# A change to a kernel

A Trainium2 kernel in raw Bass. Each change is traced through the code before it is run; then its result is given, and at the end why.

## The inputs

From the reference program:

~~~python
kernel_name = 'mk_seq_postln_d1_jaxref_r4_567ec6'
~~~

The reference program's inputs, by name, type and shape:

~~~text
L0_attn_x: float32 [16, 512, 256]
L0_attn_in_proj_w: float32 [1024, 256]
L0_attn_conv_w: float32 [512, 1, 4]
L0_attn_conv_b: float32 [512]
L0_attn_x_proj_w: float32 [48, 512]
L0_attn_dt_proj_w: float32 [512, 16]
L0_attn_dt_proj_b: float32 [512]
L0_attn_A_log: float32 [512, 16]
L0_attn_D: float32 [512]
L0_attn_out_proj_w: float32 [256, 512]
L0_attn_conv_b_w: float32 [512, 1, 4]
L0_attn_conv_b_b: float32 [512]
L0_attn_x_proj_b_w: float32 [48, 512]
L0_attn_dt_proj_b_w: float32 [512, 16]
L0_attn_dt_proj_b_b: float32 [512]
L0_attn_A_b_log: float32 [512, 16]
L0_attn_D_b: float32 [512]
L0_ffn_norm_g: float32 [256]
L0_ffn_norm_b: float32 [256]
L0_ffn_slot_g: float32 [256]
L0_ffn_slot_b: float32 [256]
L0_ffn_scale: float32 [1]
L0_ffn_slot_embeds: float32 [16, 64, 256]
L0_ffn_Wg: float32 [16, 256, 512]
L0_ffn_bg: float32 [16, 512]
L0_ffn_Wu: float32 [16, 256, 512]
L0_ffn_bu: float32 [16, 512]
L0_ffn_Wd: float32 [16, 512, 256]
L0_ffn_bd: float32 [16, 256]
~~~

## The kernel

This version passes the check below. Parts that the changes do not touch are left out, as marked.

~~~python
from contextlib import ExitStack
import math
import concourse.bass as bass
from concourse import mybir
F32 = mybir.dt.float32
I32 = mybir.dt.int32
ALU = mybir.AluOpType
ACT = mybir.ActivationFunctionType
AX_X = mybir.AxisListType.X
P = 128
LN_EPS = 1e-5
SCAN_EPS = 1e-12
HALF_NEG_LN_EPS = -0.5 * math.log(SCAN_EPS)
def halves(t):
    return t.rearrange("p a b -> p (a b)")
def make_identity(eng, ident, done):
    eng.memset(ident[:], 0.0).then_inc(done, 1)
    eng.wait_ge(done, 1)
    eng.affine_select(out=ident[:], in_=ident[:], compare_op=ALU.not_equal, fill=1.0, base=0,
                      pattern=[[-1, P]], channel_multiplier=1).then_inc(done, 1)
NORM_STEPS = 2 + 3 + 3 * 3 + 1
def norm_step(dve, k, link, src, dst, stats, mv, rstd, tmp, done):
    rows = src.shape[1]
    var = mv[:, :, 1]
    if k == 0:
        for t in range(rows):
            ins = dve.bn_stats(stats[:, t], src[:, t])
        link(ins)
    elif k == 1:
        dve.memset(tmp[:], 0.0)
        for t in range(rows):
            ins = dve.bn_aggr(mv[:, t], stats[:, t])
        link(ins)
    elif k == 2:
        link(dve.tensor_scalar(var, var, LN_EPS, None, ALU.add))
    elif k == 3:
        link(dve.tensor_scalar(tmp[:].bitcast(I32), var.bitcast(I32), 1, None, ALU.arith_shift_right))
    elif k == 4:
        link(dve.tensor_scalar(rstd[:].bitcast(I32), tmp[:].bitcast(I32), -1.0, float(0x5F3759DF), ALU.mult, ALU.add))
    elif k < NORM_STEPS - 1:
        if (k - 5) % 3 == 0:
            link(dve.scalar_tensor_tensor(out=tmp[:], in0=rstd[:], scalar=-0.5, in1=rstd[:], op0=ALU.mult, op1=ALU.mult))
        elif (k - 5) % 3 == 1:
            link(dve.tensor_tensor(tmp[:], tmp[:], var, ALU.mult))
        else:
            link(dve.scalar_tensor_tensor(out=rstd[:], in0=tmp[:], scalar=1.5, in1=rstd[:], op0=ALU.add, op1=ALU.mult))
    else:
        for t in range(rows):
            ins = dve.tensor_scalar(dst[:, t], src[:, t], mv[:, t, 0:1], rstd[:, t:t + 1], ALU.subtract, ALU.mult)
        ins.then_inc(done, 1)
NORM_LINKS = NORM_STEPS - 1
def norm_steps(dve, link, src, dst, stats, mv, rstd, tmp, done):
    for k in range(NORM_STEPS):
# ... lines 54 to 75 stand in the diff
EPILOGUE = ("out", "xnT", "rows", "cols", "rowsT", "colsT", "slots")
def sequence_stage(nc, xT, x, in_wT, conv_w, conv_b, x_wT, dt_wT, dt_b, A_log, D, out_wT,
                   slot_e, slot_g, slot_b, scale, norm_g, norm_b, bc_scr, x1_scr, pT_scr, rinv_scr, sT_scr):
    B, L, DM = x.shape
    DI = in_wT.shape[1] // 2
    NDIR, R, _ = dt_wT.shape
    N = A_log.shape[-1]
    KC = conv_w.shape[-1]
    KM, KI, LT = DM // P, DI // P, L // P
    S = slot_e.shape[0]
    E = sT_scr.shape[0]
    SE = S // E
    ST = S // P
    HS = 512
    PAD = KC - 1
    PAIRS = KI // 2
    SEG = 2 * N
    TILES = NDIR * PAIRS * SEG
    assert L == 512 and KI == 4 and KM == 2 and LT == 4 and S == 2 * HS and N == 16
    TABLE = timetable()
# ... lines 96 to 102 stand in the diff
    RING = [i % 3 for i in range(TILES // 2)]
    RING[-1] = 1
    def slots_at(t, kinds):
        return [s for s in range(SLOTS) if tile_of[s] == t and TABLE[s][0] in kinds]
    def chunk_of(t):
        return (t // SEG) % PAIRS * 2 + t % 2
    def dir_of(t):
        return t // (PAIRS * SEG)
    def state_of(t):
        return t % SEG // 2
    with ExitStack() as ctx:
        def sb(name, shape):
            return ctx.enter_context(nc.sbuf_tensor(name, shape, F32))
        def sem(name):
            return ctx.enter_context(nc.semaphore(name))
        y_ps = ctx.enter_context(nc.psum_tensor("y_ps", [P, 2, 512], F32))
        e_ps = ctx.enter_context(nc.psum_tensor("e_ps", [P, 2, 512], F32))
        f_ps = ctx.enter_context(nc.psum_tensor("f_ps", [P, 2, 512], F32))
        side = ctx.enter_context(nc.psum_tensor("side", [P, 2, 512], F32))
        w_in = sb("w_in", [P, KM, 2 * DI])
        w_conv = sb("w_conv", [P, NDIR, KI, KC])
        b_conv_half = sb("b_conv_half", [P, NDIR, KI])
        w_x = sb("w_x", [P, NDIR, KI, R + 2 * N])
        w_dt = sb("w_dt", [R, NDIR, DI])
        b_dt = sb("b_dt", [P, NDIR, KI])
        d_skip = sb("d_skip", [P, NDIR, KI])
        w_out = sb("w_out", [P, KI, DM])
        a_neg = sb("a_neg", [P, NDIR, KI, N])
        a_neg_half = sb("a_neg_half", [P, NDIR, KI, N])
        guard_bias = sb("guard_bias", [P, 1])
        one = sb("one", [P, 1])
        ident = sb("ident", [P, P])
        conv_diag = sb("conv_diag", [P, NDIR, KI, KC, P])
        d_diag = sb("d_diag", [P, NDIR, KI, P])
        seT = sb("seT", [P, KM, S])
        g_col, b_col = sb("g_col", [P, KM]), sb("b_col", [P, KM])
        xT_t = sb("xT_t", [P, KM, L])
        u = [sb(f"u{d}", [P, KI, PAD + L]) for d in range(NDIR)]
        xf_pad = u[1]
        res_gate = sb("res_gate", [P, KI, L])
        xdbl = sb("xdbl", [R + 2 * N, L])
        dt = [sb(f"dt{d}", [P, KI, L]) for d in range(NDIR)]
# ... lines 145 to 149 left out
        x1 = sb("x1", [P, LT, DM])
        xn = sb("xn", [P, LT, DM])
        xnT = sb("xnT", [P, KM, L])
        stats, mv = sb("stats", [P, LT, 6]), sb("mv", [P, LT, 2])
        rstd, tmp = sb("rstd", [P, LT]), sb("tmp", [P, LT])
        se = dt[0][:].rearrange("p a (b c) -> p (a b) c", c=DM)
        sg_bc, sb_bc = xn[:, 0], xn[:, 1]
        row_max, row_sum, row_inv = sb("row_max", [P, LT]), sb("row_sum", [P, LT]), sb("row_inv", [P, LT])
# ... lines 158 to 162 left out
        v_ring = sb("v_ring", [P, VR, L])
# ... lines 164 to 183 left out
        v_even, v_odd, v_used = sem("v_even"), sem("v_odd"), sem("v_used")
        y_evac, y_summed, yg_done = sem("y_evac"), sem("y_summed"), sem("yg_done")
# ... lines 186 to 197 left out
        class At:
# ... lines 199 to 210 left out
            def freed(self, s, more=1):
                if self.mode == "loop":
                    return self.half0 + ((len(PRO) + s) // 2 + more + CR)
                return (self.done(s) - 1) // 2 + more + CR
# ... lines 215 to 220 left out
        def _(sp):
# ... lines 222 to 232 left out
            sp.dma_start(x1[:], x[0].rearrange("(t p) d -> p t d", p=P)).then_inc(x_loaded, 16)
            def go():
                sp.sem_inc(sp_steps, 1)
            def store_bc(at, d):
                s = TABLE.index(("x0", 0) if d == 0 else ("x1", 0))
# ... lines 238 to 241 left out
            def load(at, i, c):
                d, n = i // (PAIRS * N), i % N
                ring, loaded = ((b_ring, b_loaded), (c_ring, c_loaded))[c]
                last = max(j for j in range(i - TILES // 2, i) if RING[j % (TILES // 2)] == RING[i])
                if c == 0:
                    sp.wait_ge(g_done, at.b * TILES + (2 * last + 2 + CR))
                else:
                    sp.wait_ge(v_even, at.b * (TILES // 2) + (last + 1 + CR))
                    sp.wait_ge(v_odd, at.b * (TILES // 2) + (last + 1 + CR))
# ... lines 251 to 255 left out
            def store_rowT(at, i):
                row = bass.ds(at.seq(1), 1)
                s = TABLE.index(("rowsT", i))
# ... lines 259 to 263 left out
            def store_sT(at, i):
                s = TABLE.index(("slots", i))
# ... lines 266 to 271 left out
            def store_x1(at):
                sp.wait_ge(x1_done, at.seq(1) + (1 + CR))
                go()
                sp.dma_start(x1_scr[bass.ds(at.seq(1), 1)].rearrange("o (t p) d -> p (o t) d", p=P), x1[:]).then_inc(x1_stored, 16)
            def store_rinv(at):
                sp.wait_ge(rinv_done, at.seq(1) + (1 + CR))
# ... lines 278 to 285 left out
            def side_stores(at, t):
                for s in slots_at(t, ("x0", "x1", "rowsT", "slots", "xnT")):
                    kind, i = TABLE[s]
                    if kind == "x0":
                        store_bc(at, 0)
                    if kind == "x1":
# ... lines 292 to 298 left out
            def steps(at, load_next_x):
                load(at, 0, 0)
                for i in range(TILES // 2):
                    if i + 1 < TILES // 2:
# ... lines 303 to 307 left out
                    if i == 24:
                        sp.wait_ge(xn_normed, at.b + (1 + CR))
                        sp.wait_ge(x1_stored, (at.b + 2) * 16)
                        go()
                        sp.dma_start(x1[:], x[bass.ds(at.b, 1)].rearrange("o (t p) d -> p (o t) d", p=P)).then_inc(x_loaded, 16)
# ... lines 313 to 316 left out
                for t in range(TILES - 10, TILES):
# ... lines 318 to 325 left out
            with sp.Fori(B, B + 1, 1) as b:
                at = At("epi", b, sp)
                at.seq = lambda d: b
                for s in EPI:
                    kind, i = TABLE[s]
# ... lines 331 to 337 left out
            sp.wait_ge(x1_stored, (B + 2) * 16)
            sp.wait_ge(rinv_stored, (B + 2) * 16)
            sp.wait_ge(bc_stored, (2 * B + 1) * 16)
            for q in range(2):
                sp.wait_ge(rowT_stored[q], ((B + 1) * 4 + 1) * 16)
                sp.wait_ge(sT_stored[q], ((B + 1) * 4 + 1) * KM * 16)
        @block.gpsimd
        def _(pool):
            make_identity(pool, ident, ident_done)
            pool.sem_inc(v_odd, CR)
            pool.sem_inc(g_done, CR)
            def dtu_of_pair(at, s, chunks):
                kind, c = TABLE[s]
                d = int(kind[-1])
                pool.wait_ge(dt_done, at.seq(d) * 4 + (d * PAIRS + c // 2 + 1))
                for q in chunks:
                    pool.tensor_tensor(dtu[d][:, q], dt[d][:, q], u[d][:, q, PAD:], ALU.mult).then_inc(dtu_done, 1)
            pro = At("pro", None, pool)
            for s in PRO:
                if TABLE[s] in (("dt0", 1), ("dt0", 3)):
                    dtu_of_pair(pro, s, (TABLE[s][1] - 1, TABLE[s][1]))
            with pool.Fori(0, B, 1) as b:
                at = At("loop", b, pool)
                t0 = pool.snap(b * TILES)
                t0_half = pool.snap(b * (TILES // 2))
                def inputs(t):
                    d, c, i = dir_of(t), chunk_of(t), t // 2
                    if t % (TILES // NDIR) == 0:
                        pool.wait_ge(dtu_done, b * 8 + (d + 1) * KI)
                    k = RING[i]
                    loaded = (b_loaded if t % 2 == 0 else c_loaded)[k]
                    pool.wait_ge(loaded, b * (RING.count(k) * 16) + (RING[:i].count(k) + 1) * 16)
                    pool.wait_ge(scan_done, t0 + (t - 3 + CR))
                    pool.tensor_tensor(g_ring[:, t % 4], dtu[d][:, c], b_ring[:, k], ALU.mult).then_inc(g_done, 1)
                inputs(0)
                inputs(1)
                for t in range(TILES):
                    if t + 2 < TILES:
                        inputs(t + 2)
                    if t % 2 == 1:
# ... lines 378 to 387 stand in the diff
            act.activation(a_neg[:], a_neg[:], ACT.Exp).then_inc(a_exp_done, 1)
            for k in range(KM):
                for h in range(2):
                    act.wait_ge(seT_ps, k * 2 + h + 1)
                    act.activation(seT[:, k, h * HS:(h + 1) * HS], side[:, h], ACT.Copy).then_inc(seT_done, 1)
            act.wait_ge(const_done, 1)
            def side_step(at, s, lag):
# ... lines 395 to 401 stand in the diff
                    elif kind == "res":
                        act.activation(res_gate[:, i], src, ACT.Copy, scale=0.5)
                        act.activation(res_tanh[:, i], src, ACT.Tanh, scale=0.5).then_inc(free, 1)
                    elif kind in ("conv0", "conv1"):
                        bias = b_conv_half[:, d, i:i + 1]
                        act.activation(u[d][:, i, PAD:], src, ACT.Identity, scale=0.5, bias=bias)
                        act.activation(conv_tanh[d][:, i], src, ACT.Tanh, scale=0.5, bias=bias).then_inc(free, 1)
                    elif kind in ("x0", "x1"):
                        if at.mode == "loop":
                            act.wait_ge(bc_stored, at.b * 32 + (2 - d) * 16)
                        act.activation(xdbl[0:R + N], src[0:R + N], ACT.Copy)
                        c_rows = src[R + N:R + 2 * N]
                        act.activation(xdbl[R + N:R + 2 * N], c_rows if d == 0 else c_rows[:, ::-1], ACT.Copy,
                                       scale=0.5).then_inc(free, 1)
                    elif kind in ("dt0", "dt1"):
                        bias = b_dt[:, d, i:i + 1]
                        if d == 1:
                            act.wait_ge(gate_done, at.seq(1) * KI + (i + 1))
                        act.activation(dt[d][:, i], src, ACT.Identity, bias=bias)
                        act.activation(sp_exp[d][:, i], src, ACT.Abs, bias=bias).then_inc(free, 1)
                    elif kind == "xnT":
                        act.activation(xnT[:, i], src, ACT.Identity, scale=g_col[:, i:i + 1],
                                       bias=b_col[:, i:i + 1]).then_inc(free, 1)
                    elif kind == "rows":
                        act.activation(row_t[:, i % 2 * HS:(i % 2 + 1) * HS], src, ACT.Copy).then_inc(free, 1)
                    elif kind == "rowsT":
                        act.wait_ge(rowT_stored[i % 2], at.seq(1) * 64 + (i // 2 + 1) * 16)
                        act.activation(rowT_ring[:, i % 2], src, ACT.Copy).then_inc(free, 1)
                    elif kind == "colsT":
                        act.activation(dispT_ring[:, i % 2], src, ACT.Copy).then_inc(free, 1)
                    elif kind == "slots":
                        act.wait_ge(sT_stored[i % 2], at.seq(1) * (64 * KM) + (i // 2 + 1) * (16 * KM))
                        for k in range(KM):
                            ins = act.activation(sT_ring[:, i % 2, k], src[:, k * P:(k + 1) * P], ACT.Identity,
                                                 scale=g_col[:, k:k + 1], bias=b_col[:, k:k + 1])
# ... lines 437 to 460 stand in the diff
                t0 = act.snap(b * TILES)
                t0_half = act.snap(b * (TILES // 2))
                seq4 = act.snap(b * 4)
                def decay(t):
                    d, c, n = dir_of(t), chunk_of(t), state_of(t)
                    if t % (TILES // NDIR) == 0:
                        act.wait_ge(dt_done, seq4 + (d + 1) * PAIRS)
                    act.wait_ge(scan_done, t0 + (t - 1 + CR))
                    act.activation(e_ps[:, t % 2], dt[d][:, c], ACT.Exp, scale=a_neg[:, d, c, n:n + 1])
                decay(0)
                for t in range(TILES):
                    d, c, n = dir_of(t), chunk_of(t), state_of(t)
                    if t + 1 < TILES:
                        decay(t + 1)
                    if t % (TILES // NDIR) == 0:
                        act.wait_ge(rsum_done, b * 8 + (d + 1) * KI)
                    if t % 2 == 0:
                        act.wait_ge(v_even, t0_half + (t // 2 + CR))
                    else:
                        act.wait_ge(z_done, t0 + (t - 1 + CR))
                    act.activation(f_ps[:, t % 2], rsum[d][:, c], ACT.Tanh,
                                   scale=a_neg_half[:, d, c, n:n + 1], bias=guard_bias[:]).then_inc(f_ready, 1)
                    for s in range(SLOTS):
# ... lines 484 to 490 stand in the diff
            dve.memset(guard_bias[:], HALF_NEG_LN_EPS)
            dve.memset(one[:], 1.0)
            for pad in u:
                dve.memset(pad[:, :, 0:PAD], 0.0)
            dve.memset(yg[:], 0.0)
            dve.memset(res_gate[:], 0.0)
            dve.memset(y_ps[:], 0.0).then_inc(init_done, 1)
            for sem_, n in ((side_free[0], CR), (side_free[1], CR), (scan_done, CR), (z_done, CR), (v_even, CR),
                            (x1_done, CR), (xn_normed, CR), (rinv_done, CR)):
                dve.sem_inc(sem_, n)
            dve.wait_ge(init_done, 1)
            dve.wait_ge(w_loaded, 16 * NW)
            dve.wait_ge(ident_done, 2)
            links = [0]
            def link(ins):
                links[0] += 1
                ins.then_inc(chain, 1)
                dve.wait_ge(chain, links[0])
            norm_steps(dve, link, se, se, se_stats, se_mv, se_rstd, se_tmp, se_normed)
            dve.wait_ge(se_normed, 1)
            for t in range(ST):
                ins = dve.tensor_tensor(se[:, t], se[:, t], sg_bc, ALU.mult)
            link(ins)
            for t in range(ST):
                ins = dve.tensor_tensor(se[:, t], se[:, t], sb_bc, ALU.add)
            link(ins)
            dve.tensor_scalar(se, se, scale_bc, None, ALU.mult).then_inc(se_done, 1)
            LINKS0 = links[0]
            dve.tensor_scalar(b_conv_half[:], b_conv_half[:], 0.5, None, ALU.mult)
            for d in range(NDIR):
                for c in range(KI):
                    dve.tensor_scalar(d_diag[:, d, c], ident[:], d_skip[:, d, c:c + 1], None, ALU.mult)
                    for k in range(KC):
                        dve.tensor_scalar(conv_diag[:, d, c, k], ident[:], w_conv[:, d, c, k:k + 1], None, ALU.mult)
            dve.wait_ge(a_exp_done, 1)
            dve.tensor_scalar(a_neg_half[:], a_neg[:], -0.5, None, ALU.mult).then_inc(init_done, 1)
            dve.wait_ge(init_done, 2)
            dve.tensor_scalar(a_neg[:], a_neg[:], -1.0, None, ALU.mult).then_inc(const_done, 1)
            dve.wait_ge(const_done, 1)
# ... lines 530 to 545 stand in the diff
                                             in1=u[d][:, i, PAD:], op0=ALU.add, op1=ALU.mult).then_inc(u_done[d], 1)
                if kind in ("dt0", "dt1"):
                    d = int(kind[-1])
# ... lines 549 to 573 stand in the diff
                        if d == 0:
                            out, data = out[:, ::-1], data[:, ::-1]
# ... lines 576 to 597 stand in the diff
            def norm_part(at, k):
                before = at.seq(1) * (2 * NORM_LINKS) + LINKS0
                if k == 0:
                    s = TABLE.index(("out", LT - 1))
                    dve.wait_ge(side_free[at.bank(s)], at.freed(s))
                elif k == NORM_STEPS:
                    dve.wait_ge(x1_done, at.seq(1) + (1 + CR))
                else:
                    dve.wait_ge(chain, before + (k if k < NORM_STEPS else k - 1))
                norm_step(dve, k % NORM_STEPS, lambda ins: ins.then_inc(chain, 1),
                          x1, x1 if k < NORM_STEPS else xn, stats, mv, rstd, tmp, x1_done if k < NORM_STEPS else xn_normed)
            def y_out(at, part):
                pair = slice(0, 2) if part in (1, 3) else slice(2, 4)
                if part in (1, 2):
                    dve.tensor_copy(yg[:, pair], y_ps[:]).then_inc(y_evac, 1)
                else:
                    dve.tensor_tensor(yg[:, pair], y_ps[:], yg[:, pair], ALU.add).then_inc(y_evac, 1)
            def y_gate(at, part):
                pair = slice(0, 2) if part == 3 else slice(2, 4)
                dve.wait_ge(y_evac, at.seq(1) * 4 + (part + 1))
# ... lines 618 to 624 stand in the diff
                t0 = dve.snap(b * TILES)
                def norms(t, j):
                    k = (t - NORM_TILE) * 2 + j
                    if 0 <= k < 2 * NORM_STEPS:
                        norm_part(at, k)
                def scan(t):
                    flip = (lambda ap: ap) if dir_of(t) == 0 else (lambda ap: ap[:, ::-1])
                    dve.wait_ge(f_ready, t0 + max(t, 1))
                    dve.wait_ge(g_done, t0 + (t + 1 + CR))
                    if t == 0:
                        dve.wait_ge(z_done, t0 + CR)
                    dve.tensor_tensor_scan(flip(s_ring[:, t % 3]), flip(e_ps[:, t % 2]), flip(g_ring[:, t % 4]), 0.0,
                                           ALU.mult, ALU.add).then_inc(scan_done, 1)
                def guard(t):
                    z = f_ps[:, 0] if t % 2 == 0 else z_ring[:, t // 2 % 3]
                    dve.wait_ge(f_ready, t0 + (t + 1))
                    dve.wait_ge(scan_done, t0 + (t + 1 + CR))
                    dve.scalar_tensor_tensor(out=z, in0=f_ps[:, t % 2], scalar=1.0, in1=s_ring[:, t % 3],
                                             op0=ALU.add, op1=ALU.mult).then_inc(z_done, 1)
                def times_c(t):
                    dve.wait_ge(z_done, t0 + (t + 1 + CR))
                    dve.wait_ge(v_used, t0 + ((t - VR + 2 if t else 0) + CR))
                    dve.tensor_tensor(v_ring[:, t % VR], f_ps[:, 0], c_ring[:, RING[t // 2]], ALU.mult).then_inc(v_even, 1)
                scan(0)
                for t in range(TILES):
                    part = t // SEG
                    if t % SEG == 2:
                        dve.wait_ge(v_used, t0 + (t - 2 + CR))
                        y_out(at, part)
                    if t % SEG == 3 and part in (0, 3):
                        y_gate(at, part)
                    norms(t, 0)
                    if t % 2 == 0:
                        guard(t)
                        scan(t + 1)
                        times_c(t)
                    else:
                        if t + 1 < TILES:
                            scan(t + 1)
                        guard(t)
                    norms(t, 1)
                    for s in range(SLOTS):
                        side_step(at, s, t - tile_of[s])
            epi = At("epi", None, dve)
            dve.wait_ge(v_used, B * TILES + CR)
            y_out(epi, 0)
            y_gate(epi, 0)
            for s in EPI:
# ... lines 673 to 679 stand in the diff
            pe.wait_ge(ident_done, 2)
            pe.wait_ge(se_done, 1)
            for k in range(KM):
                for h in range(2):
                    if k > 0:
                        pe.wait_ge(seT_done, h + 1)
                    for t in range(4):
                        mm = pe.transpose(side[:, h, t * P:(t + 1) * P], se[:, h * 4 + t, k * P:(k + 1) * P], ident[:])
                    mm.then_inc(seT_ps, 1)
            pe.wait_ge(seT_done, 4)
            pe.wait_ge(const_done, 1)
            pe.sem_inc(v_used, CR)
            def fill(at, s):
                kind, i = TABLE[s]
                bank = side[:, at.bank(s)]
                def read(kind, i):
                    other = TABLE.index((kind, i))
                    if at.bank(other) != at.bank(s):
                        pe.wait_ge(side_free[at.bank(other)], at.freed(other))
                pe.wait_ge(side_free[at.bank(s)], at.freed(s, 0))
                if kind in ("in0", "res"):
                    if kind == "in0" and i == 0:
                        pe.wait_ge(xT_loaded, at.seq(0) * 16 + 16)
                    m = i if kind == "in0" else KI + i
                    for k in range(KM):
                        mm = pe.matmul(bank, w_in[:, k, m * P:(m + 1) * P], xT_t[:, k], start=(k == 0), stop=(k == KM - 1))
                elif kind in ("conv0", "conv1"):
                    d = int(kind[-1])
                    if d == 0:
                        read("in0", i)
                    src = (xf_pad, u[0])[d]
                    for k in range(KC):
                        mm = pe.matmul(bank, conv_diag[:, d, i, k], src[:, i, k:k + L], start=(k == 0), stop=(k == KC - 1))
                elif kind in ("x0", "x1"):
                    d = int(kind[-1])
                    pe.wait_ge(u_done[d], at.seq(d) * KI + KI)
                    for c in range(KI):
                        mm = pe.matmul(bank[0:R + 2 * N], w_x[:, d, c], u[d][:, c, PAD:], start=(c == 0), stop=(c == KI - 1))
                elif kind in ("dt0", "dt1"):
                    d = int(kind[-1])
                    if i == 0:
                        read(f"x{d}", 0)
                    mm = pe.matmul(bank, w_dt[:, d, i * P:(i + 1) * P], xdbl[0:R], start=True, stop=True)
                elif kind == "out":
                    if i == 0:
                        pe.wait_ge(yg_done, at.seq(1) * 2 + 1)
                    for c in range(KI):
                        mm = pe.matmul(bank[:, 0:DM], yg[:, c, i * P:(i + 1) * P], w_out[:, c], start=(c == 0), stop=(c == KI - 1))
                elif kind == "xnT":
                    if i == 0:
                        pe.wait_ge(xn_normed, at.seq(1) + (1 + CR))
                    for t in range(LT):
                        mm = pe.transpose(bank[:, t * P:(t + 1) * P], xn[:, t, i * P:(i + 1) * P], ident[:])
                elif kind == "rows":
                    if i == 0:
                        for k in range(KM):
                            read("xnT", k)
                    t, h = i // 2, i % 2
                    for k in range(KM):
                        mm = pe.matmul(bank, xnT[:, k, t * P:(t + 1) * P], seT[:, k, h * HS:(h + 1) * HS],
                                       start=(k == 0), stop=(k == KM - 1))
                elif kind == "cols":
                    for k in range(KM):
                        mm = pe.matmul(bank, seT[:, k, i * P:(i + 1) * P], xnT[:, k], start=(k == 0), stop=(k == KM - 1))
                elif kind == "rowsT":
                    pe.wait_ge(prob_done, at.seq(1) * LT + (i // 2 + 1))
                    for c in range(4):
                        col = (i % 2 * 4 + c) * P
                        mm = pe.transpose(bank[:, c * P:(c + 1) * P], row_t[:, col:col + P], ident[:])
                elif kind == "colsT":
                    pe.wait_ge(disp_done, at.seq(1) * ST + (i + 1))
                    for t in range(LT):
                        mm = pe.transpose(bank[:, t * P:(t + 1) * P], disp_ring[:, i % 2, t * P:(t + 1) * P], ident[:])
                elif kind == "slots":
                    read("colsT", i)
                    for k in range(KM):
                        for t in range(LT):
                            mm = pe.matmul(bank[:, k * P:(k + 1) * P], xn[:, t, k * P:(k + 1) * P],
                                           dispT_ring[:, i % 2, t * P:(t + 1) * P], start=(t == 0), stop=(t == LT - 1))
                mm.then_inc(side_done, 1)
            pro = At("pro", None, pe)
            for s in PRO:
                fill(pro, s)
# ... lines 763 to 789 stand in the diff
                fill(epi, s)
def expert_stage(nc, sT_scr, Wg, bg, Wu, bu, Wd, bd, eo_scr):
    E, KM, _, ROWS = sT_scr.shape
    F, DO = Wd.shape[1:]
    B = eo_scr.shape[0]
    SE = ROWS // (B + 1)
    ROWS = B * SE
    KF = F // P
    NT = min(512, ROWS)
    HALVES, RT = ROWS // NT, ROWS // P
    UNITS = HALVES * KF
    NB = P // SE
    with ExitStack() as ctx:
        def sb(name, shape):
            return ctx.enter_context(nc.sbuf_tensor(name, shape, F32))
        def sem(name):
            return ctx.enter_context(nc.semaphore("x_" + name))
        gate_ps = ctx.enter_context(nc.psum_tensor("x_gate", [P, 2, 512], F32))
        up_ps = ctx.enter_context(nc.psum_tensor("x_up", [P, 2, 512], F32))
        down_ps = ctx.enter_context(nc.psum_tensor("x_down", [P, 4, 512], F32))
        wg = [sb(f"x_wg{q}", [P, KM, F]) for q in range(2)]
        wu = [sb(f"x_wu{q}", [P, KM, F]) for q in range(2)]
        wd = [sb(f"x_wd{q}", [P, KF, DO]) for q in range(2)]
        bd_bc = [sb(f"x_bd{q}", [P, DO]) for q in range(2)]
        xT = [sb(f"x_xT{q}", [P, KM, ROWS]) for q in range(2)]
        bg_t = [sb(f"x_bg{q}", [P, KF]) for q in range(2)]
        bu_t = [sb(f"x_bu{q}", [P, KF]) for q in range(2)]
        act_t = sb("x_act", [P, 4, NT])
        hT = [sb(f"x_hT{q}", [P, KF, ROWS]) for q in range(2)]
        eo = [sb(f"x_eo{q}", [P, RT, DO]) for q in range(2)]
        in_loaded = [sem(f"in_loaded{q}") for q in range(2)]
        gate_done, up_done, act_done, h_done = sem("gate_done"), sem("up_done"), sem("act_done"), sem("h_done")
        down_done, eo_done = sem("down_done"), sem("eo_done")
        eo_stored = [sem(f"eo_stored{q}") for q in range(2)]
        LOADS = 7
        block = ctx.enter_context(nc.Block())
        @block.sync
        def _(sp):
            def load(e, q):
                one = bass.ds(e, 1)
# ... lines 830 to 908 left out
def merge_stage(nc, pT_scr, rinv_scr, x1_scr, eo_scr, out):
    _, _, ST, L = pT_scr.shape
    B, _, DM = out.shape
    LT = L // P
    with ExitStack() as ctx:
        def sb(name, shape):
            return ctx.enter_context(nc.sbuf_tensor(name, shape, F32))
        def sem(name):
            return ctx.enter_context(nc.semaphore("m_" + name))
        acc = ctx.enter_context(nc.psum_tensor("m_acc", [P, 2, LT, 512], F32))
        pT = [sb(f"m_pT{q}", [P, ST, L]) for q in range(2)]
        eo = [sb(f"m_eo{q}", [P, ST, DM]) for q in range(2)]
        x1 = [sb(f"m_x1{q}", [P, LT, DM]) for q in range(2)]
        rinv = [sb(f"m_rinv{q}", [P, LT]) for q in range(2)]
        y = sb("m_y", [P, LT, DM])
        out_t = [sb(f"m_out{q}", [P, LT, DM]) for q in range(2)]
        stats, mv = sb("m_stats", [P, LT, 6]), sb("m_mv", [P, LT, 2])
        rstd, tmp = sb("m_rstd", [P, LT]), sb("m_tmp", [P, LT])
# ... lines 927 to 931 left out
        def _(sp):
            def load(b, q):
# ... lines 934 to 938 left out
                sp.dma_start(x1[q][:], x1_scr[row].rearrange("o (t p) d -> p (o t) d", p=P)).then_inc(in_loaded[q], 16)
# ... lines 940 to 958 left out
        def _(dve):
            PER = NORM_LINKS
            dve.sem_inc(out_done, 1)
            dve.sem_inc(y_done, 2 * LT)
            with dve.Fori(0, B // 2, 1) as b2:
                for q in range(2):
# ... lines 965 to 971 left out
                    for t in range(LT):
                        i = q * LT + t + 1
                        dve.wait_ge(acc_done, b2 * (2 * LT) + i)
                        dve.scalar_tensor_tensor(out=y[:, t], in0=acc[:, q, t, 0:DM], scalar=rinv[q][:, t:t + 1],
                                                 in1=x1[q][:, t], op0=ALU.mult, op1=ALU.add).then_inc(y_done, 1)
                    dve.wait_ge(y_done, (b2 + 1) * (2 * LT) + (q + 1) * LT)
# ... lines 978 to 981 left out
        def _(pe):
            with pe.Fori(0, B // 2, 1) as b2:
                for q in range(2):
                    pe.wait_ge(in_loaded[q], (b2 + 1) * (4 * 16))
                    pe.wait_ge(y_done, (b2 + 1) * (2 * LT))
                    for t in range(LT):
# ... lines 988 to 991 left out
def build(nc, a, out):
    x = a["x"]
    B, L, DM = x.shape
    N = a["A_log"].shape[-1]
    E, DM, F = a["Wg"].shape
    S = a["slots"].shape[0]
    x1 = nc.dram_tensor("x1_scr", (B + 1, L, DM), F32).ap()
# ... lines 999 to 1003 left out
    sequence_stage(nc, a["x_T"], x, a["in_proj_T"], a["conv_w"], a["conv_b"], a["x_proj_T"], a["dt_proj_T"],
                   a["dt_proj_b"], a["A_log"], a["D"], a["out_proj_T"], a["slots"], a["slot_g"], a["slot_b"],
                   a["scale"], a["norm_g"], a["norm_b"], bc, x1, pT, rinv, sT)
    expert_stage(nc, sT, a["Wg"], a["bg"], a["Wu"], a["bu"], a["Wd"], a["bd"], eo)
    merge_stage(nc, pT, rinv, x1, eo, out)
# ... lines 1009 to 1012 left out
    at = {k.split("_", 2)[2]: np.asarray(v) for k, v in inputs.items() if k.startswith("L0_attn_")}
# ... lines 1014 to 1045 left out
~~~

## The check

Each version is built for the chip and then run in the instruction-level simulator with its race detector on. The run must end, and the outputs must be finite and agree with the reference within bounds. A version can fail by a data race, a semaphore race, a deadlock, NaN or inf, wrong values, a read of memory that it has not written, or a refusal by the build. The simulator fills memory that was never written with NaN and refuses most reads of bytes that still belong to an earlier tile. The race detector takes semaphore waits and drains, with what follows from them, as order. Queue order serves between TensorE's matmuls and transposes, except in the row-tile case below; on another engine it does not order a compute instruction's write after an earlier compute instruction's read, whatever the distance. It also counts as data races, when nothing orders them, two engines on one PSUM bank and 32-partition quadrant, reads included; two matmuls from different row tiles of one tiling mode into one bank and quadrant; and two Pool instructions in which different Q7 cores both read or both write the same 16 partitions, the cores being counted from each operand's start partition. A wait on an engine's compute instruction covers its earlier compute instructions. Most reads of SBUF or PSUM bytes last written under another tensor's name are refused, padding included.

## Change 1, to the kernel above

~~~diff
--- before.py
+++ after.py
@@ -54,22 +54,23 @@
         norm_step(dve, k, link, src, dst, stats, mv, rstd, tmp, done)
 def timetable():
     order = """
-        res0 conv1_0 out0 out1 out2 out3 conv1_1 conv1_2 conv1_3 x1_0 res1 res2 dt1_0 res3 dt1_1 xnT0 xnT1
+        res0 conv1_0 out0 out1 out2 out3 conv1_1 conv1_2 conv1_3 res1 res2 x1_0 dt1_0 res3 dt1_1 xnT0 xnT1
         rows0 rows1 dt1_2 cols0 cols1 rowsT0 rowsT1 dt1_3 colsT0 colsT1 slots0 slots1
-        rows2 rows3 cols2 cols3 rowsT2 rowsT3 colsT2 colsT3 in0_0 in0_1 slots2 in0_2 slots3 in0_3 conv0_0 conv0_1
+        rows2 rows3 cols2 cols3 rowsT2 rowsT3 colsT2 in0_0 colsT3 in0_1 slots2 in0_2 slots3 in0_3 conv0_0 conv0_1
         rows4 rows5 conv0_2 cols4 cols5 conv0_3 rowsT4 rowsT5 x0_0 colsT4 colsT5 slots4 slots5 dt0_0
-        rows6 rows7 dt0_1 cols6 cols7 dt0_2 rowsT6 rowsT7 colsT6 dt0_3 colsT7 slots6 slots7"""
+        rows6 rows7 dt0_1 cols6 cols7 dt0_2 dt0_3 rowsT6 rowsT7 colsT6 colsT7 slots6 slots7"""
     return [(name[:-1].rstrip("_"), int(name[-1])) for name in order.split()]
-WEIGHT = {"out": 2.0, "res": 3.4, "conv0": 5.2, "conv1": 5.2, "x0": 4.4, "x1": 4.4, "dt0": 6.7, "dt1": 6.7, "in0": 2.2,
+WEIGHT = {"out": 2.0, "res": 3.4, "conv0": 5.2, "conv1": 5.2, "x0": 4.4, "x1": 4.4, "dt0": 5.0, "dt1": 5.0, "in0": 2.2,
           "xnT": 0.8, "rows": 3.3, "cols": 3.4, "rowsT": 1.0, "colsT": 1.0, "slots": 2.2}
-OUT_TILE, IN_TILE = 4, 64
-def slot_tiles(table, last):
+IN_TILE = 64
+def slot_tiles(table, last, seg):
     tiles, first_in = [], table.index(("in0", 0))
     for slots, begin, end in ((table[:first_in], 0, IN_TILE), (table[first_in:], IN_TILE, last)):
+        turns = [t for t in range(begin, end) if t % seg >= 4]
         total, before = sum(WEIGHT[kind] for kind, _ in slots), 0.0
         for kind, _ in slots:
-            least = OUT_TILE if kind == "out" else 0
-            tiles.append(max(begin + int(before / total * (end - begin)), least, tiles[-1] if tiles else 0))
+            tile = turns[int(before / total * len(turns))]
+            tiles.append(max([tile] + tiles[-1:] + [t + 2 for t in tiles[-2:-1]]))
             before += WEIGHT[kind]
     return tiles
 PROLOGUE = ("in0", "conv0", "x0", "dt0")
@@ -96,7 +97,9 @@
     SLOTS = len(TABLE)
     PRO = [s for s, (k, _) in enumerate(TABLE) if k in PROLOGUE]
     EPI = [s for s, (k, _) in enumerate(TABLE) if k in EPILOGUE]
-    tile_of = slot_tiles(TABLE, TILES - 5)
+    tile_of = slot_tiles(TABLE, TILES - 3, SEG)
+    SKIPS = {10: ((0, 0, 0),), 14: ((0, 1, 0),), 26: ((1, 0, 0),), 29: ((1, 1, 0),),
+             38: ((0, 0, 1),), 42: ((0, 1, 1),), 50: ((1, 0, 1),), 54: ((1, 1, 1),)}
     NORM_TILE = 12
     CR = 256
     VR = 6
@@ -378,10 +381,10 @@
                         pool.wait_ge(z_done, t0 + (t + 1 + CR))
                         pool.tensor_tensor(v_ring[:, t % VR], z_ring[:, t // 2 % 3], c_ring[:, RING[t // 2]],
                                            ALU.mult).then_inc(v_odd, 1)
-                    for lag in (9, 10):
+                    for lag in (8, 9):
                         for s in slots_at(t - lag, ("dt0", "dt1")):
                             if TABLE[s][1] % 2 == 1:
-                                dtu_of_pair(at, s, (TABLE[s][1] - 10 + lag,))
+                                dtu_of_pair(at, s, (TABLE[s][1] - 9 + lag,))
         @block.scalar
         def _(act):
             act.wait_ge(w_loaded, 16 * NW)
@@ -395,7 +398,7 @@
                 kind, i = TABLE[s]
                 src, free = side[:, at.bank(s)], side_free[at.bank(s)]
                 d = int(kind[-1]) if kind[-1] in "01" else None
-                if lag == 3 and kind not in ("out", "cols"):
+                if lag == 2 and kind not in ("out", "cols"):
                     act.wait_ge(side_done, at.done(s))
                     if kind == "in0":
                         act.activation(xf_pad[:, i, PAD:], src, ACT.Copy).then_inc(free, 1)
@@ -437,24 +440,24 @@
                         ins.then_inc(free, 1)
                 if kind in ("dt0", "dt1"):
                     count = at.seq(d) * 8 + (d * KI + i + 1)
-                    if lag == 4:
+                    if lag == 3:
                         act.wait_ge(free, at.freed(s))
                         act.activation(sp_exp[d][:, i], sp_exp[d][:, i], ACT.Exp, scale=-1.0).then_inc(exp_done, 1)
-                    if lag == 7 and i % 2 == 1:
+                    if lag == 6 and i % 2 == 1:
                         act.wait_ge(fix_done, count)
                         act.activation(sp_one[d][:, i - 1:i + 1], sp_one[d][:, i - 1:i + 1], ACT.Ln).then_inc(ln_done, 1)
-                if kind == "rows" and i % 2 == 1 and lag == 5:
+                if kind == "rows" and i % 2 == 1 and lag == 4:
                     t = i // 2
                     act.wait_ge(rmax_done, at.seq(1) * LT + (t + 1))
                     act.activation(row_t[:], row_t[:], ACT.Exp, bias=row_max[:, t:t + 1],
                                    accum_out=row_sum[:, t:t + 1]).then_inc(prob_done, 1)
-                if kind == "cols" and lag == 4:
+                if kind == "cols" and lag == 3:
                     act.wait_ge(cmax_done, at.seq(1) * ST + (i + 1))
                     act.activation(disp_ring[:, i % 2], src, ACT.Exp, bias=col_max[:, i:i + 1],
                                    accum_out=col_sum[:, i:i + 1]).then_inc(free, 1)
             pro = At("pro", None, act)
             for s in PRO:
-                for lag in range(3, 11):
+                for lag in range(2, 10):
                     side_step(pro, s, lag)
             with act.Fori(0, B, 1) as b:
                 at = At("loop", b, act)
@@ -484,7 +487,7 @@
                         side_step(at, s, t - tile_of[s])
             epi = At("epi", None, act)
             for s in EPI:
-                for lag in range(3, 11):
+                for lag in range(2, 10):
                     side_step(epi, s, lag)
         @block.vector
         def _(dve):
@@ -530,16 +533,16 @@
             def side_step(at, s, lag):
                 kind, i = TABLE[s]
                 src, free = side[:, at.bank(s)], side_free[at.bank(s)]
-                if kind == "out" and lag == 3:
+                if kind == "out" and lag == 2:
                     if i == 0:
                         dve.wait_ge(x_loaded, at.seq(1) * 16 + 16)
                     dve.wait_ge(side_done, at.done(s))
                     dve.tensor_tensor(x1[:, i], src[:, 0:DM], x1[:, i], ALU.add).then_inc(free, 1)
-                if kind == "res" and lag == 5:
+                if kind == "res" and lag == 4:
                     dve.wait_ge(free, at.freed(s))
                     dve.scalar_tensor_tensor(out=res_gate[:, i], in0=res_tanh[:, i], scalar=1.0, in1=res_gate[:, i],
                                              op0=ALU.add, op1=ALU.mult).then_inc(gate_done, 1)
-                if kind in ("conv0", "conv1") and lag == 5:
+                if kind in ("conv0", "conv1") and lag == 4:
                     d = int(kind[-1])
                     dve.wait_ge(free, at.freed(s))
                     dve.scalar_tensor_tensor(out=u[d][:, i, PAD:], in0=conv_tanh[d][:, i], scalar=1.0,
@@ -549,25 +552,25 @@
                     count = at.seq(d) * 8 + (d * KI + i + 1)
                     pairs = at.seq(d) * 4 + (d * PAIRS + i // 2 + 1)
                     dt_c, exp_c, one_c = dt[d][:, i], sp_exp[d][:, i], sp_one[d][:, i]
-                    if lag == 5:
+                    if lag == 4:
                         dve.wait_ge(exp_done, count)
                         dve.tensor_scalar(one_c, exp_c, 1.0, None, ALU.add).then_inc(one_done, 1)
-                    if lag == 6:
+                    if lag == 5:
                         dve.wait_ge(one_done, count)
                         dve.scalar_tensor_tensor(out=exp_c, in0=one_c, scalar=1.0, in1=exp_c,
                                                  op0=ALU.subtract, op1=ALU.subtract).then_inc(fix_done, 1)
-                    if lag == 7:
+                    if lag == 6:
                         dve.wait_ge(fix_done, count)
                         dve.scalar_tensor_tensor(out=dt_c, in0=dt_c, scalar=0.0, in1=exp_c,
                                                  op0=ALU.max, op1=ALU.subtract).then_inc(max_done, 1)
-                    if lag == 8 and i % 2 == 1:
+                    if lag == 7 and i % 2 == 1:
                         dve.wait_ge(max_done, count)
                         dve.wait_ge(ln_done, pairs)
                         dve.tensor_tensor(dt[d][:, i - 1:i + 1], dt[d][:, i - 1:i + 1], sp_one[d][:, i - 1:i + 1],
                                           ALU.add).then_inc(dt_done, 1)
-                    if lag in (9, 10) and i % 2 == 1:
+                    if lag in (8, 9) and i % 2 == 1:
                         dve.wait_ge(dt_done, pairs)
-                        c = i - 10 + lag
+                        c = i - 9 + lag
                         rsum_c, dt_c = rsum[d][:, c], dt[d][:, c]
                         dve.memset(rsum_c[:, L - 1:L] if d == 0 else rsum_c[:, 0:1], 0.0)
                         out, data = (rsum_c[:, 0:L - 1], dt_c[:, 1:L]) if d == 0 else (rsum_c[:, 1:L], dt_c[:, 0:L - 1])
@@ -576,22 +579,22 @@
                         dve.tensor_tensor_scan(out, one[:].broadcast_to([P, L - 1]), data, 0.0,
                                                ALU.mult, ALU.add).then_inc(rsum_done, 1)
                 if kind == "rows" and i % 2 == 1:
-                    if lag == 4:
+                    if lag == 3:
                         dve.wait_ge(free, at.freed(s))
                         dve.tensor_reduce(row_max[:, i // 2:i // 2 + 1], row_t[:], AX_X, ALU.max,
                                           negate=True).then_inc(rmax_done, 1)
-                    if lag == 6 and i // 2 == LT - 1:
+                    if lag == 5 and i // 2 == LT - 1:
                         dve.wait_ge(prob_done, at.seq(1) * LT + LT)
                         dve.wait_ge(rinv_stored, at.seq(1) * 16 + 16)
                         dve.reciprocal(row_inv[:], row_sum[:]).then_inc(rinv_done, 1)
                 if kind == "cols":
-                    if lag == 3:
+                    if lag == 2:
                         dve.wait_ge(side_done, at.done(s))
                         dve.tensor_reduce(col_max[:, i:i + 1], src, AX_X, ALU.max, negate=True).then_inc(cmax_done, 1)
-                    if lag == 5:
+                    if lag == 4:
                         dve.wait_ge(free, at.freed(s))
                         dve.reciprocal(col_inv[:, i:i + 1], col_sum[:, i:i + 1]).then_inc(cinv_done, 1)
-                    if lag == 6:
+                    if lag == 5:
                         dve.wait_ge(cinv_done, at.seq(1) * ST + (i + 1))
                         dve.tensor_scalar(disp_ring[:, i % 2], disp_ring[:, i % 2], col_inv[:, i:i + 1], None,
                                           ALU.mult).then_inc(disp_done, 1)
@@ -618,7 +621,7 @@
                 dve.tensor_tensor(yg[:, pair], yg[:, pair], res_gate[:, pair], ALU.mult).then_inc(yg_done, 1)
             pro = At("pro", None, dve)
             for s in PRO:
-                for lag in range(3, 11):
+                for lag in range(2, 10):
                     side_step(pro, s, lag)
             with dve.Fori(0, B, 1) as b:
                 at = At("loop", b, dve)
@@ -673,7 +676,7 @@
                 if TABLE[s] == ("xnT", 0):
                     for k in range(2 * NORM_STEPS):
                         norm_part(epi, k)
-                for lag in range(3, 11):
+                for lag in range(2, 10):
                     side_step(epi, s, lag)
         @block.tensor
         def _(pe):
@@ -763,27 +766,22 @@
             with pe.Fori(0, B, 1) as b:
                 at = At("loop", b, pe)
                 t0_half = pe.snap(b * (TILES // 2))
-                for t in range(TILES):
-                    d, c = dir_of(t), t % 2
-                    if t % SEG == 0:
-                        pe.wait_ge(y_evac, b * 4 + (t // SEG + 1))
-                        if d == 0:
-                            for q in range(2):
-                                pe.matmul(y_ps[:, q], d_diag[:, 0, chunk_of(t) + q], u[0][:, chunk_of(t) + q, PAD:],
-                                          start=True, stop=True, skip_group_check=True)
-                    if t in (2 * SEG - 1, 2 * SEG):
-                        for q in range(2):
-                            ch = (2 if t < 2 * SEG else 0) + q
-                            pe.matmul(y_ps[:, q], d_diag[:, 1, ch], u[1][:, ch, PAD:],
-                                      start=(t == 2 * SEG), stop=True, skip_group_check=True)
-                    if t % 2 == 0:
-                        pe.wait_ge(v_even, t0_half + (t // 2 + 1 + CR))
-                    else:
-                        pe.wait_ge(v_odd, t0_half + (t // 2 + 1 + CR))
-                    pe.matmul(y_ps[:, c], ident[:], v_ring[:, t % VR], start=(t // SEG == 3 and state_of(t) == 0), stop=True,
-                              skip_group_check=True).then_inc(v_used, 1)
+                for turn in range(TILES + 2):
+                    t = turn - 2
+                    if t >= 0:
+                        if t % SEG == 0:
+                            pe.wait_ge(y_evac, b * 4 + (t // SEG + 1))
+                        if t % 2 == 0:
+                            pe.wait_ge(v_even, t0_half + (t // 2 + 1 + CR))
+                        else:
+                            pe.wait_ge(v_odd, t0_half + (t // 2 + 1 + CR))
+                        pe.matmul(y_ps[:, t % 2], ident[:], v_ring[:, t % VR], start=(state_of(t) == 0), stop=True,
+                                  skip_group_check=True).then_inc(v_used, 1)
+                    for d, q, pair in SKIPS.get(t, ()):
+                        pe.matmul(y_ps[:, q], d_diag[:, d, 2 * pair + q], u[d][:, 2 * pair + q, PAD:],
+                                  start=False, stop=True, skip_group_check=True)
                     for s in range(SLOTS):
-                        if tile_of[s] == t:
+                        if tile_of[s] == turn:
                             fill(at, s)
             epi = At("epi", None, pe)
             for s in EPI:
~~~

### Trace

1. Hunks, in order.
 - `timetable`: x1_0 moves behind res1 and res2, in0_0 ahead of colsT3, dt0_3 ahead of rowsT6. The dt weights become 5.0.
 - `slot_tiles`: `turns` keeps only tiles with `t % seg >= 4`, a spacing rule over two slots is added, and `OUT_TILE` is dropped.
 - `tile_of` gets the end `TILES - 3`. `SKIPS` is new. `NORM_TILE = 12` stays as context.
 - Pool: the dtu lags go from 9, 10 to 8, 9.
 - ACT: every side lag drops by one (evacuation 3 to 2, exp 4 to 3, and so on), and the prologue and epilogue ranges become 2 to 9.
 - DVE: the same drop for out, res, conv, dt, rows and cols.
 - PE: the loop runs `TILES + 2` turns. The y matmul of tile `turn - 2` comes first, then the skips, then the fills of `turn`. `start` is set at state 0 in every part, and the D-skip matmuls use `start=False`.

2. Sizes. N = 16 and SEG = 32. NDIR is 2 by the names and PAIRS is 2, so TILES = 128. The table has 72 slots, and PRO has 4 + 4 + 1 + 4 = 13. The first group in `slot_tiles` is everything before in0_0, now 36 slots. Its weight is res 13.6, conv1 20.8, out 8, x1 4.4, dt1 20, xnT 1.6, rows 13.2, cols 13.6, rowsT 4, colsT 3, slots 4.4, in total 106.6. `turns` holds 4..31 and 36..63, 56 entries.

3. PE skips: is the accumulation still right? Part 0 starts q0 at t = 0 and q1 at t = 1 with `start=(state_of(t) == 0)`. The skips at 10, 14, 26 and 29 follow, with chunks 0 and 1 of both directions. Part 1 starts at 32 and 33, with skips at 38, 42, 50 and 54 for chunks 2 and 3. Parts 2 and 3 start afresh, and `y_out` copies parts 0 and 1 and adds parts 2 and 3. Each D term enters once. The PSUM page of the Trainium skill says `first_mm` clears the bits of the bank and overwrites, and that a matmul without it adds where the bit is set; each skip adds onto columns that the start matmul has set. The sums hold.

4. Is u[1] ready for the skip at t = 26, turn 28? The PE wait is in the x1 fill: `pe.wait_ge(u_done[d], at.seq(d) * KI + KI)`. The weight before x1_0 is 39.0, so its index is int(39.0 / 106.6 * 56) = 20 and its tile is 24. The fill of turn 24 precedes turn 28 on PE, so the conv1 results have been waited for. u[1] is overwritten by in0 only from tile 64, after a `side_done` wait that covers the skips. No race there.

5. Does the x1_0 fill at turn 24 block for ever? conv1_3 has weight 27.0 before it: index 14, tile 18. DVE finishes it at 18 + 4 = 22. At turn 24, PE has issued y matmuls 0..22, a count of 23. `times_c(22)` asks for 22 - 6 + 2 = 18. That leaves room.

6. Pool before direction 1: `inputs(64)` is issued at t = 62 and waits for `dtu_done` of eight. dt1_3 has 78.8 before it: index 41, which is the 14th entry of the second run, 36 + 13 = 49. Spacing: rowsT0 has index 40, tile 48, and rowsT1 has 77.8, index 40, tile 48, raised if cols1 requires it. cols1 has 73.4, index 38, tile 46, so rowsT1 stays at 48. dt1_3 is max(49, 48, 48 + 2) = 50. The second dtu is at 50 + 9 = 59, before 62. This closes on the schedule itself.

7. Now the out slots, whose guard `OUT_TILE` was removed. Does out0 still wait long enough? Its weight before is 8.6, index 4, tile 8. DVE gates yg at t = 3, and the fill waits `yg_done, at.seq(1) * 2 + 1`. Nothing is lost on that side.

8. The other side is the norm, which reads x1 after out3. Will out3 be evacuated before the norm begins? Tiles by hand:
 - res0: 0, index 0, tile 4.
 - conv1_0: 3.4, index 1, tile 5.
 - out0: 8.6, index 4, tile 8.
 - out1: 10.6, index 5, tile 9.
 - out2: 12.6, index 6, tile 10, with spacing out0 + 2 = 10.
 - out3: 14.6 * 56 / 106.6 = 7.67, index 7, tile 11, with spacing out1 + 2 = 11.

 The evacuation is on DVE: `if kind == "out" and lag == 2:` with `dve.tensor_tensor(x1[:, i], src[:, 0:DM], x1[:, i], ALU.add).then_inc(free, 1)`. DVE calls `side_step(at, s, t - tile_of[s])`, so it is issued at t = 13.

9. The norm: `k = (t - NORM_TILE) * 2 + j`, so k = 0 falls at t = 12, j = 0. `norm_part(at, 0)` takes `s = TABLE.index(("out", LT - 1))`, slot 5, and issues `dve.wait_ge(side_free[at.bank(s)], at.freed(s))`. In loop mode `freed` is half0 + (13 + 5) // 2 + 1 + CR = half0 + 10 + CR.

10. Could another increment satisfy that wait? The bank lookup is left out, but the count by halves and the fill's `freed(s, 0)` fit alternate banks by ordinal. out3 has ordinal 18; ordinals 0, 2, ..., 16 give nine releases, and the tenth is out3's own. The next user of the bank, conv1_2 (ordinal 20), fills only after `at.freed(s, 0)`, which again needs the tenth. So no other engine can supply it.

11. What sits behind that wait? It is on the Vector queue at t = 12, ahead of the scan and guard of t = 12 and of the side steps of t = 12 and 13. The instruction that gives the tenth release stands later on the same in-order queue. DVE therefore waits on itself, already at b = 0. ACT, Pool, PE and SP then stop behind it. A check against the version before: the group then weighed 106.6 + 1.0 + 6.8 = 114.4 over 64 tiles, out3 had int(14.6 / 114.4 * 64) = 8, and its lag of 3 put the evacuation at 11, before the norm at 12. The shorter lag does not make up for the three tiles out3 moved.

12. Remaining places, briefly. ACT exp at lag 3 feeds DVE at 4; fix at 5 feeds Ln at 6; Ln feeds the add at 7; each consumer is later or on a higher lag. cols: cmax at 2, exp at 3, reciprocal at 4, multiply at 5. These stay consistent. The pro and epi ranges 2 to 9 cover all lags, and in the epilogue the norm runs at xnT0, after the out slots. The SP stores are partly left out and are not needed for the verdict.

13. Weighing. The skip reads of u[1] looked riskiest and are held by the `u_done` wait before turn 28. The out3 release at t = 13 against the norm's wait at t = 12 is certain on every schedule, since both are on DVE's own queue, and it comes in the first trip before any output is complete. The forecast is a hang.

Verdict before the run: it deadlocks (chance of passing: 3 in 100).

### Result

The version deadlocked.

~~~text
DeadlockException: Deadlock detected!
simulate(): machine quiescent with 31 timeline(s) still parked — deadlock:
  core 0 I-2034: parked on SemWait { wait: SyncWait { sync_type: semaphore, id: 130, ant_name: Some("z_done"), wait_mode: sem_ge_reg, wait_value: None, wait_reg: Some("Pool_tmp_2031") }, receive_overhead_ns: 35 }
  core 0 I-287: parked on SemWait { wait: SyncWait { sync_type: semaphore, id: 131, ant_name: Some("v_even"), wait_mode: sem_ge_reg, wait_value: None, wait_reg: Some("SP_tmp_283") }, receive_overhead_ns: 0 }
  core 0 I-3016: parked on SemWait { wait: SyncWait { sync_type: semaphore, id: 129, ant_name: Some("scan_done"), wait_mode: sem_ge_reg, wait_value: None, wait_reg: Some("Activation_tmp_3013") }, receive_overhead_ns: 8 }
  core 0 I-4703: parked on SemWait { wait: SyncWait { sync_type: semaphore, id: 114, ant_name: Some("side_free0"), wait_mode: sem_ge_reg, wait_value: None, wait_reg: Some("DVE_tmp_4700") }, receive_overhead_ns: 7 }
  core 0 I-6754: parked on SemWait { wait: SyncWait { sync_type: semaphore, id: 115, ant_name: Some("side_free1"), wait_mode: sem_ge_reg, wait_value: None, wait_reg: Some("PE_tmp_6741") }, receive_overhead_ns: 29 }
[cut]
~~~

## Trying a fix

Steps 8 to 11 of the trace found this fault. The DVE line parked on `side_free0` is the norm's wait for out3 at t = 12; PE on `side_free1` fits conv1_1, whose bank out2 would release at 12. The norm must begin after t = 13, hence `NORM_TILE = 14`.

~~~diff
--- before.py
+++ after.py
@@ -101,5 +101,5 @@
     SKIPS = {10: ((0, 0, 0),), 14: ((0, 1, 0),), 26: ((1, 0, 0),), 29: ((1, 1, 0),),
              38: ((0, 0, 1),), 42: ((0, 1, 1),), 50: ((1, 0, 1),), 54: ((1, 1, 1),)}
-    NORM_TILE = 12
+    NORM_TILE = 14
     CR = 256
     VR = 6
~~~

At t = 14 DVE has already issued the out3 evacuation, so its wait can end. The thirty steps then run through t = 28, ahead of xnT0 at tile 37 and the reload at `i == 24`. `x1_done` moves from t = 19 to t = 21. The new risk is the left-out place where SP calls `store_x1`: placed very early, it would hold back ring loads. A later race hidden by the hang is the other risk; both look smaller than the gain. Chance of passing: 77 in 100.

The patched version passed the check.

The run confirms that with `NORM_TILE = 14` the hang is gone and that no race or wrong value lay behind it in the simulator; the patched version was not run on a chip. The patch cures the fault and adds no wait. It keeps every hunk of the change and gives up the norm's earlier start by two trips. Placing the out slots earlier in `timetable` is another place to try; it was not run. The forecast's risk about `store_x1` concerned left-out lines and did not occur.

## Why change 1 failed

The rule comes from the code and the PSUM page of the Trainium skill: the Vector queue is strict FIFO, so an instruction behind a parked wait cannot release it. Before the change out3 was evacuated in trip 11, ahead of the norm's wait in trip 12. A chip would hang too: the wait is unsatisfiable, which the skill's hang page lists as a cause (not run).

The trace in hindsight. The forecast was right, and by the real cause. Steps 8, 9 and 11 decided it, and they hold. Step 10 rested on the left-out bank lookup and count; the message's `side_free0` agrees with out3's even ordinal 18. The skips of steps 3 and 4 and the lags of step 12 stand unaltered in the patched version, which passed.

To carry over. When slots are moved to later tiles and their lags shortened, recompute the trip of each release and compare it with fixed-trip waits such as `NORM_TILE` on the same in-order engine; a wait placed ahead of its only releasing instruction there never ends.
